# A change to a kernel

A Trainium2 kernel in Tile for eight cores. Each change is traced through the code before it is run; then its result is given, and at the end why.

## The inputs

From the reference program:

~~~python
kernel_name = 'mk_conv_seq_d2_conv_nchw512_f4ee38'
~~~

The reference program's inputs, by name, type and shape, before any split over the cores:

~~~text
x: bfloat16 [8, 512, 32, 32]
L0_conv_gn_weight: bfloat16 [512]
L0_conv_gn_bias: bfloat16 [512]
L0_conv_w_qkv: bfloat16 [1536, 512]
L0_conv_b_qkv: bfloat16 [1536]
L0_conv_w_proj: bfloat16 [512, 512]
L0_conv_b_proj: bfloat16 [512]
L1_conv_gamma: bfloat16 [512]
L1_conv_beta: bfloat16 [512]
L1_conv_q_w: bfloat16 [512, 512]
L1_conv_q_b: bfloat16 [512]
L1_conv_k_w: bfloat16 [512, 512]
L1_conv_k_b: bfloat16 [512]
L1_conv_v_w: bfloat16 [512, 512]
L1_conv_v_b: bfloat16 [512]
L1_conv_p_w: bfloat16 [512, 512]
L1_conv_p_b: bfloat16 [512]
~~~

## The kernel

This version passes the check below.

~~~python
from collections import deque
from contextlib import ExitStack
from concourse import bass, mybir
from concourse.libnrt import PhysicalAddress, logical_to_physical_core_id
from concourse.kernels.custom_comms.operand import get_peer_info
ET = mybir.EngineType
AF = mybir.ActivationFunctionType
OP = mybir.AluOpType
BF = mybir.dt.bfloat16
F32 = mybir.dt.float32
I32 = mybir.dt.int32
T = 1024
C = 512
LIM_LO = 2.0 ** -40
LIM_HI = 2.0 ** 40
def input_shard_spec():
    eight = ("core_a", "core_b", "hbm")
    return {"x": (eight, None, None, None), "L0_conv_w_proj": (eight, None), "L1_conv_k_w": (None, eight), "L1_conv_p_w": (eight, None)}
def make_identity(nc, t):
    nc.gpsimd.memset(t, 1.0)
    nc.gpsimd.affine_select(out=t, in_=t, pattern=[[-1, 128]], compare_op=OP.is_equal, fill=0.0, base=0, channel_multiplier=1)
def make_blocks(nc, t, size, value):
    n = 128 // size
    v = t.rearrange("p (g i) -> p g i", i=size)
    nc.gpsimd.memset(t, value)
    nc.gpsimd.affine_select(out=v, in_=v, pattern=[[-size, n], [0, size]], compare_op=OP.is_ge, fill=0.0, base=0, channel_multiplier=1)
    nc.gpsimd.affine_select(out=v, in_=v, pattern=[[size, n], [0, size]], compare_op=OP.is_ge, fill=0.0, base=size - 1, channel_multiplier=-1)
def kernel(tc, ins, outs):
    nc = tc.nc
    out = outs[0]
    ov = out.rearrange("b (ct p) h w -> p b ct (h w)", p=128)
    x_d = ins["x"].rearrange("b (ct p) h w -> p (b ct) (h w)", p=128)
    CH = 256
    NCH = T // CH
    with ExitStack() as es:
        const = es.enter_context(tc.tile_pool(name="const", bufs=1))
        work = es.enter_context(tc.tile_pool(name="work", bufs=1))
        pp = es.enter_context(tc.tile_pool(name="pp", bufs=4))
        pc = es.enter_context(tc.tile_pool(name="pc", bufs=2))
        small = es.enter_context(tc.tile_pool(name="small", bufs=4))
        psS = es.enter_context(tc.tile_pool(name="psS", bufs=3, space=bass.MemoryType.PSUM))
        psM = es.enter_context(tc.tile_pool(name="psM", bufs=2, space=bass.MemoryType.PSUM))
        es.enter_context(tc.manual_schedule(engines={ET.PE, ET.DVE, ET.Activation}))
        x = work.tile([128, 4, T], BF, name="x")
        for ct in range(4):
            (nc.sync if ct % 2 == 0 else nc.scalar).dma_start(out=x[:, ct], in_=x_d[:, ct])
        bq = ins["L0_conv_b_qkv"].rearrange("(hp h2 three j) -> three hp h2 j", h2=2, three=3, j=64)
        GW, GB, BQ, BP, GAM, BET, QB, VB2, PB, BV = range(10)
        names = {GW: "L0_conv_gn_weight", GB: "L0_conv_gn_bias", BP: "L0_conv_b_proj", GAM: "L1_conv_gamma", BET: "L1_conv_beta",
                 QB: "L1_conv_q_b", VB2: "L1_conv_v_b", PB: "L1_conv_p_b"}
        rows_a = const.tile([12, 128], BF, name="rows_a")
        rows_b = const.tile([28, 128], BF, name="rows_b")
        def load_vec(eng, i):
            dst = rows_a[4 * i:4 * i + 4, :] if i < 3 else rows_b[4 * i - 12:4 * i - 8, :]
            if i in names:
                eng.dma_start(out=dst, in_=ins[names[i]].rearrange("(a b) -> a b", b=128))
            else:
                eng.dma_start(out=dst.rearrange("a (h2 j) -> a h2 j", h2=2), in_=bq[0 if i == BQ else 2])
        load_vec(nc.sync, GW)
        load_vec(nc.sync, GB)
        load_vec(nc.sync, BQ)
        wr = work.tile([128, 4, C], BF, name="wr")
        nc.sync.dma_start(out=wr[:], in_=ins["L0_conv_w_qkv"].rearrange("(h x) c -> x h c", x=192)[0:128, 0:4])
        own = work.tile([128, C], BF, name="own")
        ownp = work.tile([64, C], BF, name="ownp")
        pid = nc.sync.partition_id()
        wown = ins["L0_conv_w_qkv"]
        nc.sync.dma_start(out=own[0:64], in_=wown[bass.ds(pid * 192 + 128, 64), :])
        nc.sync.dma_start(out=own[64:128], in_=wown[bass.ds((pid // 2) * 192 + (pid % 2) * 64 + 768, 64), :])
        nc.sync.dma_start(out=ownp[:], in_=ins["L0_conv_w_proj"][:, :])
        warm = const.tile([128, 512], BF, name="warm")
        nc.vector.memset(warm[:], 0.0)
        warmx = const.tile([128, 1], F32, name="warmx")
        nc.scalar.activation(warmx[:], warm[:, 0:1], AF.Exp)
        ident = const.tile([128, 128], BF, name="ident")
        make_identity(nc, ident[:])
        m16 = const.tile([128, 128], F32, name="m16")
        make_blocks(nc, m16[:], 16, 1.0 / 16)
        mhalf = const.tile([128, 4], F32, name="mhalf")
        nc.gpsimd.memset(mhalf[:], -0.5)
        m64 = const.tile([128, 128], F32, name="m64")
        make_blocks(nc, m64[:], 64, 1.0 / 64 / T)
        ones = const.tile([128, 128], BF, name="ones")
        nc.gpsimd.memset(ones[:], 1.0)
        mine = const.tile([128, 640], BF, name="mine")
        nc.gpsimd.memset(mine[:, 512:640], 0.0)
        vt = [work.tile([128, 8, 65], BF, name=f"vt{i}") for i in range(8)]
        for sb in range(8):
            nc.gpsimd.memset(vt[sb][:, :, 64:65], 1.0)
        def spin(n):
            ps = psS.tile([128, 512], F32, tag="S", name="spin")
            for i in range(n):
                nc.tensor.matmul(ps[:], lhsT=warm[:, 0:128], rhs=warm[:], start=True, stop=True)
        mine_a = work.tile([128, 4, 192], BF, name="mine_a", tag="r_L1_conv_q_w")
        every_a = work.tile([128, 8, 4 * 192], BF, name="every_a")
        ea = every_a[:].rearrange("p r (ct i) -> p r ct i", i=192)
        wT = [work.tile([128, 4, C], BF, name=f"wT{k}") for k in range(2)]
        wpT = work.tile([128, 4, C], BF, name="wpT")
        def flip_w(hp):
            ps = psS.tile([128, 2, 4, 128], BF, tag="S", name="tps")
            for e in range(2):
                for ct in range(4):
                    nc.tensor.transpose(ps[:, e, ct], wr[:, 2 * hp + e, ct * 128:(ct + 1) * 128], ident[:])
            def evac():
                for k in range(2):
                    nc.scalar.copy(wT[k][:, :, hp * 128:hp * 128 + 128].rearrange("p ct (e j) -> p e ct j", e=2), ps[:, :, :, 64 * k:64 * k + 64])
            return evac
        def flip_own():
            ps = psS.tile([128, 4, 192], BF, tag="S", name="ops")
            for ct in range(4):
                nc.tensor.transpose(ps[:, ct, 0:128], own[:, ct * 128:(ct + 1) * 128], ident[:])
                nc.tensor.transpose(ps[:, ct, 128:192], ownp[:, ct * 128:(ct + 1) * 128], ident[:64, :64])
            nc.scalar.copy(mine_a[:], ps[:])
        def gather_a():
            with tc.collective(replica_groups=[list(range(8))], shared_outs=[every_a[:]], sems=1) as cg:
                cg.remote_dma_broadcast_einops(every_a[:], mine_a[:].rearrange("p a b -> p (a b)"), remote_sem=cg.sems[0], repeat="R p f -> S p R f")
                cg.wait_inc(cg.sems[0], 16, acquire=[every_a[:]])
            for k in range(2):
                nc.gpsimd.tensor_copy(wT[k][:, :, 256:512].rearrange("p ct (h i) -> p ct h i", h=4),
                                      ea.rearrange("p (h k) ct i -> p k ct h i", k=2)[:, k, :, :, 64:128])
            nc.gpsimd.tensor_copy(wpT[:].rearrange("p ct (r i) -> p ct r i", r=8), ea[:, :, :, 128:192].rearrange("p r ct i -> p ct r i"))
        def affine(st, w, b):
            g = psM.tile([128, 4, 2], F32, tag="m", name="gps")
            gf = g[:].rearrange("p a b -> p (a b)")
            nc.tensor.matmul(gf, lhsT=m16[:], rhs=st[:].rearrange("p a b -> p (a b)"), start=True, stop=True)
            nc.tensor.transpose(vps[:], rows_a[:], ident[:12, :12])
            var = small.tile([128, 4], F32, name="var")
            gs = small.tile([128, 4, 2], F32, name="gs")
            nc.vector.tensor_copy(gs[:], g[:])
            nc.vector.tensor_tensor(var[:], gs[:, :, 0], gs[:, :, 0], OP.mult)
            nc.vector.tensor_tensor(var[:], gs[:, :, 1], var[:], OP.subtract)
            rs = small.tile([128, 4], F32, name="rs")
            nc.vector.tensor_scalar(var[:], in0=var[:], scalar1=0.0, scalar2=1e-5, op0=OP.max, op1=OP.add)
            nc.gpsimd.tensor_tensor(rs[:], var[:], mhalf[:, 0:4], OP.pow)
            late()
            flip_own()
            spin(4)
            nc.vector.tensor_copy(va[:].rearrange("p a b -> p (a b)"), vps[:])
            a = small.tile([128, 4], F32, name="a_g1")
            d = small.tile([128, 4], F32, name="d_g1")
            mw = small.tile([128, 4], F32, name="mw")
            nc.vector.tensor_tensor(mw[:], gs[:, :, 0], w, OP.mult)
            nc.vector.tensor_tensor(a[:], rs[:], w, OP.mult)
            nc.vector.tensor_tensor(d[:], rs[:], mw[:], OP.mult)
            nc.vector.tensor_tensor(d[:], b, d[:], OP.subtract)
            return a, d
        st1 = const.tile([128, 4, 2], F32, name="st1")
        junk = work.tile([128, T], BF, name="junk")
        va = const.tile([128, 3, 4], F32, name="va")
        vps = psM.tile([128, 12], BF, tag="m", name="vps")
        nc.scalar.activation(junk[:], x[:, 1], AF.Identity, scale=1.0 / T, accum_out=st1[:, 1, 0:1])
        nc.scalar.activation(junk[:], x[:, 1], AF.Square, scale=1.0 / 32, accum_out=st1[:, 1, 1:2])
        half3 = small.tile([128, 2], F32, name="half3")
        nc.scalar.activation(junk[:, 0:512], x[:, 3, 0:512], AF.Identity, scale=1.0 / T, accum_out=half3[:, 0:1])
        nc.scalar.activation(junk[:, 0:512], x[:, 3, 0:512], AF.Square, scale=1.0 / 32, accum_out=half3[:, 1:2])
        bs = {ct: small.tile([128, 2, 6], F32, name=f"bs{ct}") for ct in (0, 2, 3)}
        ag = {ct: small.tile([128, 2], F32, name=f"ag{ct}") for ct in (0, 2, 3)}
        m2 = small.tile([128, 1], F32, name="m2")
        def bn(ct, k):
            nc.vector.bn_stats(bs[ct][:, k], x[:, ct, k * 512:(k + 1) * 512])
        def agg(ct):
            nc.vector.bn_aggr(ag[ct][:], bs[ct][:].rearrange("p a b -> p (a b)"))
        def moments(ct):
            nc.vector.tensor_copy(st1[:, ct, 0:1], ag[ct][:, 0:1])
            nc.vector.scalar_tensor_tensor(st1[:, ct, 1:2], in0=ag[ct][:, 0:1], scalar=ag[ct][:, 0:1], in1=ag[ct][:, 1:2], op0=OP.mult, op1=OP.add)
        bn(0, 0)
        bn(0, 1)
        bn(2, 0)
        agg(0)
        bn(2, 1)
        moments(0)
        nc.vector.bn_stats(bs[3][:, 0], x[:, 3, 512:1024])
        agg(2)
        nc.vector.bn_aggr(ag[3][:], bs[3][:, 0])
        moments(2)
        nc.vector.scalar_tensor_tensor(m2[:], in0=ag[3][:, 0:1], scalar=ag[3][:, 0:1], in1=ag[3][:, 1:2], op0=OP.mult, op1=OP.add)
        nc.vector.scalar_tensor_tensor(st1[:, 3, 0:1], in0=ag[3][:, 0:1], scalar=0.5, in1=half3[:, 0:1], op0=OP.mult, op1=OP.add)
        nc.vector.scalar_tensor_tensor(st1[:, 3, 1:2], in0=m2[:], scalar=0.5, in1=half3[:, 1:2], op0=OP.mult, op1=OP.add)
        spin(12)
        flip_w(0)()
        late = flip_w(1)
        a1, d1 = affine(st1, va[:, GW], va[:, GB])
        gather_a()
        wks = work.tile([128, 4, 64], BF, name="wks")
        wps = work.tile([64, C], BF, name="wps")
        def load_w(name):
            t = work.tile([128, 4, C], BF, name="r_" + name)
            nc.sync.dma_start(out=t[:], in_=ins[name].rearrange("(ot p) c -> p ot c", p=128))
            return t
        for i in (BET, GAM, QB, VB2, BV, BP, PB):
            load_vec(nc.sync, i)
        w_qr = load_w("L1_conv_q_w")
        nc.sync.dma_start(out=wks[:], in_=ins["L1_conv_k_w"].rearrange("(ot p) c -> p ot c", p=128))
        nc.sync.dma_start(out=wps[:], in_=ins["L1_conv_p_w"][:, :])
        w_vr = load_w("L1_conv_v_w")
        h = work.tile([128, 4, T], BF, name="h")
        for th in range(2):
            cols = slice(th * 512, (th + 1) * 512)
            for ct in range(3):
                nc.vector.tensor_scalar(h[:, ct, cols], in0=x[:, ct, cols], scalar1=a1[:, ct:ct + 1], scalar2=d1[:, ct:ct + 1], op0=OP.mult, op1=OP.add)
            nc.scalar.activation(h[:, 3, cols], x[:, 3, cols], AF.Identity, scale=a1[:, 3:4], bias=d1[:, 3:4])
        q = [work.tile([128, T], BF, name=f"q{i}") for i in range(4)]
        k_ = [work.tile([128, T], BF, name=f"k{i}") for i in range(4)]
        aT = work.tile([128, 8, C], BF, name="aT")
        a_ = work.tile([128, 4, T], BF, name="a_")
        rall = const.tile([128, 72], F32, name="rall")
        rl0 = rall[:, 0:64].rearrange("p (a b) -> p a b", b=4)
        rl1 = rall[:, 64:72].rearrange("p (a b) -> p a b", b=2)
        rls = []
        def g_qk(hp, w, th):
            dst = (q if w == 0 else k_)[hp]
            ps = psM.tile([128, 512], F32, tag="m", name="qps")
            for ct in range(4):
                nc.tensor.matmul(ps[:], lhsT=wT[w][:, ct, hp * 128:(hp + 1) * 128], rhs=h[:, ct, th * 512:(th + 1) * 512], start=ct == 0, stop=ct == 3)
                if ct < 3:
                    yield
            if w == 1 and hp == 0:
                nc.scalar.copy(dst[:, th * 512:(th + 1) * 512], ps[:])
            elif w == 1:
                nc.vector.tensor_copy(dst[:, th * 512:(th + 1) * 512], ps[:])
            else:
                nc.vector.tensor_scalar(dst[:, th * 512:(th + 1) * 512], in0=ps[:], scalar1=va[:, BQ, hp:hp + 1], scalar2=None, op0=OP.add)
        def g_v(sb):
            ps = psM.tile([128, 512], F32, tag="m", name="vps2")
            for ct in range(4):
                nc.tensor.matmul(ps[:], lhsT=h[:, ct, sb * 128:(sb + 1) * 128], rhs=ea[:, :, ct, 0:64], start=ct == 0, stop=ct == 3)
                if ct < 3:
                    yield
            nc.vector.tensor_copy(vt[sb][:, :, 0:64], ps[:].rearrange("p (a b) -> p a b", b=64))
        def score(g):
            hp, th, sb = g // 16, g % 16 // 8, g % 8
            if g % 8 == 0:
                P[hp, th] = pp.tile([128, 2, 8, 512], BF, tag="P", name="P")
            S = psS.tile([128, 2, 512], F32, tag="S", name="S")
            for e in range(2):
                nc.tensor.matmul(S[:, e], lhsT=k_[hp][64 * e:64 * e + 64, sb * 128:(sb + 1) * 128],
                                 rhs=q[hp][64 * e:64 * e + 64, th * 512:(th + 1) * 512], start=True, stop=True)
            nc.scalar.activation(P[hp, th][:, :, sb], S[:], AF.Exp, scale=0.125)
        def g_av(hp, e, half):
            head = 2 * hp + e
            ps = psM.tile([128, 4, 65], F32, tag="m", name="avps")
            for i in range(4):
                for sb in range(8):
                    nc.tensor.matmul(ps[:, i], lhsT=P[hp, half][:, e, sb, i * 128:(i + 1) * 128], rhs=vt[sb][:, head], start=sb == 0, stop=sb == 7)
                if i < 3:
                    yield
            r = rl0[:, 2 * head + half]
            nc.vector.reciprocal(r, ps[:, :, 64])
            nc.vector.tensor_tensor(aT[:, half * 4:half * 4 + 4, head * 64:head * 64 + 64], ps[:, :, 0:64],
                                    r.unsqueeze(2).broadcast_to([128, 4, 64]), OP.mult)
        P = {}
        qk_half = lambda *a: list(g_qk(*a))
        v_proj = lambda *a: list(g_v(*a))
        attend = lambda *a: list(g_av(*a))
        def flip(hp, half, act=False):
            tp = psM.tile([128, 512], BF, tag="m", name="atp")
            for i in range(4):
                nc.tensor.transpose(tp[:, i * 128:(i + 1) * 128], aT[:, half * 4 + i, hp * 128:(hp + 1) * 128], ident[:])
            (nc.scalar.copy if act else nc.vector.tensor_copy)(a_[:, hp, half * 512:(half + 1) * 512], tp[:])
        every = work.tile([128, 8, 640], BF, name="every")
        M_t = work.tile([128, 4, C], BF, name="M", tag="wr")
        M = [M_t[:, 0:2], M_t[:, 2:4]]
        brow = const.tile([1, 2, C], BF, name="brow")
        vec = const.tile([128, 7, 4], F32, name="vec")
        vecb = const.tile([128, 7, 4], BF, name="vecb")
        raw = const.tile([128, 2, 4, 64], BF, name="raw")
        wpsT = const.tile([128, 4, 64], BF, name="wpsT")
        def vectors():
            ps = psM.tile([128, 28], BF, tag="m", name="vps2")
            nc.tensor.transpose(ps[:], rows_b[:], ident[:28, :28])
            nc.vector.tensor_copy(vec[:].rearrange("p a b -> p (a b)"), ps[:])
            nc.vector.tensor_copy(vecb[:].rearrange("p a b -> p (a b)"), ps[:])
        def col(i):
            return vec[:, i - 3]
        def colb(i, ct):
            return vecb[:, i - 3, ct:ct + 1]
        def flip_p():
            ps = psM.tile([128, 4, 64], BF, tag="m", name="pps")
            for mt in range(4):
                nc.tensor.transpose(ps[:, mt], wps[:, mt * 128:(mt + 1) * 128], ident[:64, :64])
            nc.vector.tensor_copy(wpsT[:], ps[:])
        def g_fold(i, l, r):
            ps = psM.tile([128, 4, 64], F32, tag="m", name="fps")
            for cb in range(4):
                for ot in range(4):
                    nc.tensor.matmul(ps[:, cb], lhsT=l[:, ot, cb * 128:(cb + 1) * 128], rhs=r[:, ot], start=ot == 0, stop=ot == 3)
                if cb % 2 == 0:
                    yield
            nc.vector.tensor_copy(raw[:, i], ps[:])
            nc.vector.tensor_tensor(mine[:, 256 * i:256 * i + 256].rearrange("p (a b) -> p a b", b=64), ps[:],
                                    col(GAM).unsqueeze(2).broadcast_to([128, 4, 64]), OP.mult)
        def fold_bias():
            ps = psM.tile([1, 2, 64], F32, tag="m", name="rps")
            for i, (b, w) in enumerate(((QB, wks), (VB2, wpsT))):
                for ct in range(4):
                    nc.tensor.matmul(ps[:, i], lhsT=colb(b, ct), rhs=w[:, ct], start=ct == 0, stop=False)
                for ct in range(4):
                    nc.tensor.matmul(ps[:, i], lhsT=colb(BET, ct), rhs=raw[:, i, ct], start=False, stop=ct == 3)
            nc.vector.tensor_copy(mine[0:1, 512:640], ps[:].rearrange("p a b -> p (a b)"))
        def gather():
            with tc.collective(replica_groups=[list(range(8))], shared_outs=[every[:]], sems=1) as cg:
                cg.remote_dma_broadcast_einops(every[:], mine[:], remote_sem=cg.sems[0], repeat="R p f -> S p R f")
                cg.wait_inc(cg.sems[0], 16, acquire=[every[:]])
        b0 = const.tile([128, 4], F32, name="b0")
        b1 = const.tile([128, 4], F32, name="b1")
        ub = const.tile([128, 4], F32, name="ub")
        def carried():
            ps = psM.tile([128, 4], F32, tag="m", name="bps")
            for ob in range(4):
                for ct in range(4):
                    nc.tensor.matmul(ps[:, ob:ob + 1], lhsT=wpT[:, ct, ob * 128:(ob + 1) * 128], rhs=colb(BV, ct), start=ct == 0, stop=ct == 3)
            nc.vector.tensor_tensor(b0[:], ps[:], col(BP), OP.add)
        def spread():
            for i in range(2):
                nc.gpsimd.tensor_copy(M[i][:].rearrange("p ct (r i) -> p r ct i", i=64), every[:, :, 128 * i:128 * i + 128].rearrange("p r (ct i) -> p r ct i", i=64))
            nc.gpsimd.tensor_copy(brow[:].rearrange("p b (r i) -> p r b i", i=64), every[0:1, :, 512:640].rearrange("p r (b i) -> p r b i", i=64))
        def gathered_bias():
            ps = psM.tile([128, 2, 4], F32, tag="m", name="gbps")
            for i in range(2):
                for cb in range(4):
                    nc.tensor.matmul(ps[:, i, cb:cb + 1], lhsT=brow[:, i, cb * 128:(cb + 1) * 128], rhs=ones[0:1, 0:1], start=True, stop=True)
            nc.vector.tensor_tensor(ub[:], ps[:, 0], col(GAM), OP.mult)
            nc.vector.tensor_tensor(b1[:], ps[:, 1], col(PB), OP.add)
        for w in range(2):
            qk_half(0, w, 0)
        qk_half(0, 1, 1)
        qk = lambda *a: ("b", lambda: g_qk(*a))
        vp = lambda sb: ("b", lambda: g_v(sb))
        av = lambda *a: ("b", lambda: g_av(*a))
        fd = lambda *a: ("b", lambda: g_fold(*a))
        fl = lambda hp, half: ("s", lambda: flip(hp, half))
        def publish():
            fold_bias()
            gather()
            spread()
        order = deque([
            qk(0, 0, 1), vp(0), vp(1), vp(2), vp(3), vp(4), qk(1, 0, 0), qk(1, 1, 0), vp(5), qk(1, 1, 1), vp(6), vp(7), qk(1, 0, 1),
            av(0, 0, 0), av(0, 1, 0), qk(2, 0, 0), qk(2, 1, 0), av(0, 0, 1), fl(0, 0), av(0, 1, 1), qk(2, 1, 1),
            av(1, 0, 0), fl(0, 1), qk(2, 0, 1), av(1, 1, 0), av(1, 0, 1), fl(1, 0), qk(3, 0, 0), qk(3, 1, 0), av(1, 1, 1), qk(3, 1, 1), ("s", vectors),
            av(2, 0, 0), fl(1, 1), qk(3, 0, 1), av(2, 1, 0), ("s", flip_p), av(2, 0, 1), fd(0, w_qr, wks), fl(2, 0), av(2, 1, 1), fd(1, w_vr, wpsT), fl(2, 1),
            av(3, 0, 0), ("s", publish), av(3, 1, 0), ("s", carried)])
        smalls, state = deque(), dict(now=None, done=0, fresh=True)
        def step():
            while state["now"] is None:
                if not order:
                    return False
                kind, f = order.popleft()
                if kind == "s":
                    smalls.append(f)
                else:
                    state.update(now=f(), done=0)
            if next(state["now"], 0) is None:
                state["done"] += 1
            else:
                state.update(now=None, fresh=False)
            return True
        quota, spent = 0.0, 0
        total = 4 * sum(kind == "b" for kind, _ in order)
        for g0 in range(0, 64, 3):
            for g in range(g0, min(g0 + 3, 64)):
                score(g)
                quota += 70 / 30 if g < 30 else (total - 70) / 34
            state["fresh"] = True
            while spent < quota and step():
                spent += 1
                if smalls and state["now"] is not None and (state["done"] == 3 or state["fresh"] and state["done"] <= 2):
                    smalls.popleft()()
        while step() or smalls:
            while smalls:
                smalls.popleft()()
        x1 = work.tile([128, 4, T], BF, name="x1")
        xb = work.tile([128, 4, T], BF, name="xb", tag="x")
        h2 = work.tile([128, 4, T], BF, name="h2", tag="h")
        u = work.tile([128, 4, T], BF, name="u", tag="aT")
        sAB = const.tile([128, 4, 2, 2], F32, name="sAB")
        pr = {}
        added = {(1, 1), (2, 1), (3, 1)}
        def proj(ob, th, cts, addx=False):
            if (ob, th) not in pr:
                if (ob, th) == (1, 1):
                    pr[ob, th] = psM.tile([128, 512], F32, tag="m", name="pps")[:]
                elif th:
                    pr[ob, th] = psS.tile([128, 512], F32, tag="S", name="pps")[:]
                else:
                    both = psS.tile([128, 2, 512], F32, tag="S", name="pps")
                    pr[ob, th], pr[ob + 1, th] = both[:, 0], both[:, 1]
            cols = slice(th * 512, (th + 1) * 512)
            if addx:
                nc.tensor.matmul(pr[ob, th], lhsT=ident[:], rhs=x[:, ob, cols], start=True, stop=False)
            for ct in cts:
                nc.tensor.matmul(pr[ob, th], lhsT=wpT[:, ct, ob * 128:(ob + 1) * 128], rhs=a_[:, ct, cols], start=ct == 0 and (ob, th) not in added, stop=ct == 3)
        def finish0(ob, th, mode=0):
            cols = slice(th * 512, (th + 1) * 512)
            sa, sb = sAB[:, ob, th, 0:1], sAB[:, ob, th, 1:2]
            if mode == 2:
                nc.scalar.activation(x1[:, ob, cols], pr[ob, th], AF.Identity, bias=b0[:, ob:ob + 1], accum_out=sa)
                nc.scalar.activation(junk[:, cols], pr[ob, th], AF.Square, bias=b0[:, ob:ob + 1], accum_out=sb)
                return
            nc.vector.scalar_tensor_tensor(x1[:, ob, cols], in0=pr[ob, th], scalar=b0[:, ob:ob + 1], in1=x[:, ob, cols], op0=OP.add, op1=OP.add, accum_out=sa)
            if mode == 1:
                nc.vector.scalar_tensor_tensor(junk[:, 0:512], in0=x1[:, ob, cols], scalar=1.0, in1=x1[:, ob, cols], op0=OP.mult, op1=OP.mult, accum_out=sb)
            else:
                nc.scalar.activation(junk[:, cols], x1[:, ob, cols], AF.Square, accum_out=sb)
        rs2 = {}
        def stats2(o):
            g = psM.tile([128, 2, 2], F32, tag="m", name="gps2")
            for th in range(2):
                nc.tensor.matmul(g[:], lhsT=m64[:], rhs=sAB[:, o:o + 2, th], start=th == 0, stop=th == 1)
            gs = small.tile([128, 2, 2], F32, name="gs2")
            nc.vector.tensor_copy(gs[:], g[:])
            var = small.tile([128, 2], F32, name="var2")
            nc.vector.tensor_tensor(var[:], gs[:, :, 0], gs[:, :, 0], OP.mult)
            nc.vector.tensor_tensor(var[:], gs[:, :, 1], var[:], OP.subtract)
            rs = small.tile([128, 2], F32, name="rs2")
            nc.vector.tensor_scalar(var[:], in0=var[:], scalar1=0.0, scalar2=1e-5, op0=OP.max, op1=OP.add)
            nc.gpsimd.tensor_tensor(rs[:], var[:], mhalf[:, 0:2], OP.pow)
            for i in range(2):
                rs2[o + i] = gs[:, i, 0:1], rs[:, i:i + 1]
        def apply2(ob):
            m, rs = rs2[ob]
            for th in range(2):
                cols = slice(th * 512, (th + 1) * 512)
                nc.vector.tensor_scalar(h2[:, ob, cols], in0=x1[:, ob, cols], scalar1=m, scalar2=rs, op0=OP.subtract, op1=OP.mult)
        for ob in range(2):
            proj(ob, 0, (0, 1, 2))
        flip(3, 0)
        attend(3, 0, 1)
        proj(0, 0, (3,))
        proj(1, 0, (3,))
        finish0(0, 0)
        finish0(1, 0)
        attend(3, 1, 1)
        proj(2, 0, (0, 1, 2, 3))
        proj(3, 0, (0, 1, 2, 3))
        flip(3, 1, act=True)
        finish0(2, 0)
        finish0(3, 0)
        proj(1, 1, (0, 1, 2), addx=True)
        proj(0, 1, (0, 1, 2))
        proj(1, 1, (3,))
        proj(0, 1, (3,))
        finish0(0, 1, 1)
        finish0(1, 1, 2)
        proj(2, 1, (0, 1, 2, 3), addx=True)
        stats2(0)
        finish0(2, 1, 2)
        proj(3, 1, (0, 1, 2, 3), addx=True)
        finish0(3, 1, 2)
        gathered_bias()
        spin(2)
        apply2(0)
        apply2(1)
        ut = {}
        def u_part(cb, th, cts):
            if (cb, th) not in ut:
                if cb < 3:
                    if (cb, 0) not in ut:
                        both = psS.tile([128, T], F32, tag="S", name="ups")
                        ut[cb, 0], ut[cb, 1] = both[:, 0:512], both[:, 512:1024]
                else:
                    ut[cb, th] = psM.tile([128, 512], F32, tag="m", name="ups2")[:]
            for ct in cts:
                nc.tensor.matmul(ut[cb, th], lhsT=M[ct // 2][:, ct % 2, cb * 128:(cb + 1) * 128], rhs=h2[:, ct, th * 512:(th + 1) * 512], start=ct == 0, stop=ct == 3)
        def u_all(cbs, cts):
            for cb in cbs:
                for th in range(2):
                    u_part(cb, th, cts)
        def u_out(cb, th, eng):
            cols = slice(th * 512, (th + 1) * 512)
            if eng == 0:
                nc.scalar.activation(u[:, cb, cols], ut[cb, th], AF.Identity, bias=ub[:, cb:cb + 1], scale=col(GAM)[:, cb:cb + 1])
            else:
                nc.vector.tensor_scalar(u[:, cb, cols], in0=ut[cb, th], scalar1=col(GAM)[:, cb:cb + 1], scalar2=ub[:, cb:cb + 1], op0=OP.mult, op1=OP.add)
        u_all((0, 1, 2), (0,))
        stats2(2)
        u_all((0, 1, 2), (1,))
        apply2(2)
        u_all((3,), (0, 1))
        apply2(3)
        u_all((0, 1, 2, 3), (2,))
        for cb in (3, 0, 1, 2):
            for th in range(2):
                u_part(cb, th, (3,))
            for th in range(2):
                u_out(cb, th, th)
        vn = [work.tile([128, C], BF, name=f"vn{i}", tag=f"vt{i}") for i in range(8)]
        def vn_proj(sb):
            ps = psM.tile([128, 512], F32, tag="m", name="nps")
            for ct in range(4):
                nc.tensor.matmul(ps[:], lhsT=h2[:, ct, sb * 128:(sb + 1) * 128], rhs=every[:, :, 256 + ct * 64:320 + ct * 64], start=ct == 0, stop=ct == 3)
            if sb % 2:
                nc.vector.tensor_copy(vn[sb][:], ps[:])
            else:
                nc.scalar.copy(vn[sb][:], ps[:])
        scale2 = float(C) ** -0.5
        grp = T // CH
        def scores1(ci, Pc, sg):
            S = psS.tile([128, grp, CH], F32, tag="S", name="S1")
            for i in range(grp):
                sb = sg * grp + i
                for ct in range(4):
                    nc.tensor.matmul(S[:, i], lhsT=h2[:, ct, sb * 128:(sb + 1) * 128], rhs=u[:, ct, ci * CH:(ci + 1) * CH], start=ct == 0, stop=ct == 3)
            nc.scalar.activation(Pc[:, sg * grp:(sg + 1) * grp], S[:], AF.Exp, scale=scale2)
        recv = [pp.tile([128, 8, 4, CH], BF, tag="P", name="recv") for _ in range(NCH)]
        flag = const.tile([1, 8], I32, name="flag")
        flags = const.tile([1, 8, 8], I32, name="flags")
        nc.gpsimd.memset(flag[:], 0)
        ccs = ExitStack()
        cc = ccs.enter_context(tc.collective(replica_groups=[list(range(8))], shared_outs=[r[:] for r in recv] + [flags[:]], sems=2 * NCH + 4))
        ys = [work.tile([128, 4, CH], BF, name=f"y{ci}", tag=f"q{ci}") for ci in range(NCH)]
        def send(ci):
            cols = slice(ci * CH, (ci + 1) * CH)
            rv = recv[ci]
            y = ys[ci]
            last = ci + 1 == NCH
            groups = [(ob, ob + 1) for ob in range(4)] if last else [(0, 2), (2, 3), (3, 4)] if ci + 2 == NCH else [(0, 2), (2, 4)]
            s0 = 2 * ci + last
            for arm in tc.SwitchCoreId([ET.Pool, ET.SP], n=128):
                rank = arm.logical % 8
                PA = lambda l: PhysicalAddress.from_phys(logical_to_physical_core_id(l, arm.node_id_4), node_id=arm.node_id_4)
                dst = PA(arm.logical - rank)
                if rank:
                    p = get_peer_info(arm.pa, dst)
                    for i, (o0, o1) in enumerate(groups):
                        cc.remote_dma(rv[:, rank, o0:o1], y[:, o0:o1], remote_sem=cc.sems[s0 + i], pid=p.peer_pid, routing_id=p.peer_routing_id, dma_engine_mask=p.peer_dma_mask)
                else:
                    if ci == 0:
                        cc.wait_entry_barrier(synchronizes=[])
                    tot = sum(get_peer_info(PA(arm.logical + j), dst).peer_dma_mask.bit_count() for j in range(1, 8))
                    for i, (o0, o1) in enumerate(groups):
                        if not last or i == 0:
                            for a, b in groups if last else [(o0, o1)]:
                                nc.sync.dma_start(out=ov[:, 0, a:b, cols], in_=y[:, a:b])
                        cc.wait_inc(cc.sems[s0 + i], tot, acquire=[rv[:, :, o0:o1]])
                        for ob in range(o0, o1):
                            nc.sync.dma_start(out=ov[:, 1:8, ob, cols], in_=rv[:, 1:8, ob])
        def rowsum1(Pc):
            lp = psS.tile([128, 2], F32, tag="S", name="lps")
            for i in range(2):
                for sb in range(8):
                    nc.tensor.matmul(lp[:, i:i + 1], lhsT=Pc[:, sb, i * 128:(i + 1) * 128], rhs=ones[:, 0:1], start=sb == 0, stop=sb == 7)
            r = rl1[:, len(rls)]
            rls.append(r)
            nc.vector.reciprocal(r, lp[:])
            dg = small.tile([128, 2, 128], BF, name="dg", bufs=2)
            for i in range(2):
                nc.vector.tensor_scalar(dg[:, i], in0=ident[:], scalar1=r[:, i:i + 1], scalar2=None, op0=OP.mult)
            return dg
        def spread1(dg):
            ps = psS.tile([128, CH], F32, tag="S", name="rbps")
            nc.tensor.matmul(ps[:], lhsT=ones[:], rhs=dg[:].rearrange("p a b -> p (a b)"), start=True, stop=True)
            rl = small.tile([128, CH], F32, name="rl", bufs=2)
            nc.scalar.copy(rl[:], ps[:])
            return rl
        def raise_flag():
            hi = small.tile([128, 1], F32, name="hi")
            nc.vector.tensor_reduce(hi[:], rall[:], axis=mybir.AxisListType.X, op=OP.max)
            lo = small.tile([128, 1], F32, name="lo")
            nc.vector.tensor_reduce(lo[:], rall[:], axis=mybir.AxisListType.X, op=OP.min)
            ok = small.tile([128, 1], F32, name="ok")
            nc.vector.tensor_scalar(ok[:], in0=lo[:], scalar1=LIM_LO, scalar2=None, op0=OP.is_ge)
            nc.vector.scalar_tensor_tensor(ok[:], in0=hi[:], scalar=LIM_HI, in1=ok[:], op0=OP.is_le, op1=OP.mult)
            bad = small.tile([128, 1], BF, name="bad")
            nc.vector.tensor_scalar(bad[:], in0=ok[:], scalar1=-1.0, scalar2=1.0, op0=OP.mult, op1=OP.add)
            return bad
        def send_flag(bad):
            ps = psS.tile([1, 1], F32, tag="S", name="badps")
            nc.tensor.matmul(ps[:], lhsT=bad[:], rhs=ones[:, 0:1], start=True, stop=True)
            nc.vector.tensor_copy(flag[:, 0:1], ps[:])
        def attend1(ci, Pc, rl, ob, mid=None):
            ps = psM.tile([128, CH], F32, tag="m", name="ops")
            for sb in range(8):
                nc.tensor.matmul(ps[:], lhsT=vn[sb][:, ob * 128:(ob + 1) * 128], rhs=Pc[:, sb], start=sb == 0, stop=sb == 7)
            if mid is not None:
                rl = spread1(mid)
            tmp = small.tile([128, CH], BF, name="tmp")
            nc.vector.tensor_tensor(tmp[:], ps[:], rl[:], OP.mult)
            nc.vector.tensor_tensor(ys[ci][:, ob], tmp[:], xb[:, ob, ci * CH:(ci + 1) * CH], OP.add)
            return rl
        Pc = [pc.tile([128, 8, CH], BF, tag="Pc", name="Pc")]
        for sb in range(4):
            vn_proj(sb)
        scores1(0, Pc[0], 0)
        scores1(0, Pc[0], 1)
        vn_proj(4)
        vn_proj(5)
        dg = rowsum1(Pc[0])
        vn_proj(6)
        vn_proj(7)
        rl = spread1(dg)
        for ob in range(4):
            nc.vector.tensor_scalar(xb[:, ob], in0=x1[:, ob], scalar1=b1[:, ob:ob + 1], scalar2=None, op0=OP.add)
        for ci in range(NCH):
            more = ci + 1 < NCH
            if more:
                Pc.append(pc.tile([128, 8, CH], BF, tag="Pc", name="Pc"))
                if ci + 2 < NCH:
                    scores1(ci + 1, Pc[ci + 1], 0)
            rl = attend1(ci, Pc[ci], rl, 0, None if more else dg)
            attend1(ci, Pc[ci], rl, 1)
            if ci + 2 == NCH:
                scores1(ci + 1, Pc[ci + 1], 0)
            if not more:
                send_flag(bad)
            if more and ci + 2 < NCH:
                scores1(ci + 1, Pc[ci + 1], 1)
            attend1(ci, Pc[ci], rl, 2)
            if ci + 2 == NCH:
                scores1(ci + 1, Pc[ci + 1], 1)
            elif more:
                dg = rowsum1(Pc[ci + 1])
            attend1(ci, Pc[ci], rl, 3)
            if ci + 2 == NCH:
                dg = rowsum1(Pc[ci + 1])
            elif more:
                rl = spread1(dg)
            if ci + 2 == NCH:
                bad = raise_flag()
            send(ci)
        cc.remote_dma_broadcast_einops(flags[:], flag[:], remote_sem=cc.sems[2 * NCH + 3], repeat="R p f -> S p R f")
        cc.wait_inc(cc.sems[2 * NCH + 3], 16, acquire=[flags[:]])
        ccs.close()
        anybad = const.tile([1, 1], I32, name="anybad")
        nc.vector.tensor_reduce(anybad[:], flags[:].rearrange("p a b -> p (a b)"), axis=mybir.AxisListType.X, op=OP.max)
        def softmax_rows(S, scale):
            Sf = S[:].rearrange("p a b -> p (a b)")
            nm = small.tile([128, 1], F32, name="nm")
            nc.vector.tensor_reduce(nm[:], Sf, axis=mybir.AxisListType.X, op=OP.max)
            nc.vector.tensor_scalar(nm[:], in0=nm[:], scalar1=-scale, scalar2=None, op0=OP.mult)
            Pn = pc.tile([128, 8, 128], BF, tag="Pc", name="Pn")
            l = small.tile([128, 1], F32, name="lrow")
            nc.scalar.activation(Pn[:].rearrange("p a b -> p (a b)"), Sf, AF.Exp, scale=scale, bias=nm[:], accum_out=l[:])
            nc.vector.reciprocal(l[:], l[:])
            nc.vector.tensor_scalar(Pn[:], in0=Pn[:], scalar1=l[:], scalar2=None, op0=OP.mult)
            tp = psM.tile([128, 8, 128], BF, tag="m", name="ptp")
            for sb in range(8):
                nc.tensor.transpose(tp[:, sb], Pn[:, sb], ident[:])
            PT = pc.tile([128, 8, 128], BF, tag="Pc", name="PT")
            nc.vector.tensor_copy(PT[:], tp[:])
            return PT
        v = nc.values_load(anybad[0:1, 0:1], min_val=0, max_val=128)
        with tc.If(v > 0):
            x = work.tile([128, 4, T], BF, name="x", tag="x")
            h = work.tile([128, 4, T], BF, name="h", tag="h")
            for ct in range(4):
                nc.sync.dma_start(out=x[:, ct], in_=x_d[:, ct])
                nc.vector.tensor_scalar(h[:, ct], in0=x[:, ct], scalar1=a1[:, ct:ct + 1], scalar2=d1[:, ct:ct + 1], op0=OP.mult, op1=OP.add)
            q = [work.tile([128, T], BF, name=f"q{i}", tag=f"q{i}") for i in range(4)]
            k_ = [work.tile([128, T], BF, name=f"k{i}", tag=f"k{i}") for i in range(4)]
            vt = [work.tile([128, 8, 65], BF, name=f"vt{i}", tag=f"vt{i}") for i in range(8)]
            aT = work.tile([128, 8, C], BF, name="aT", tag="aT")
            for hp in range(4):
                for w in range(2):
                    for th in range(2):
                        qk_half(hp, w, th)
            for sb in range(8):
                v_proj(sb)
            for hp in range(4):
                for tb in range(8):
                    for e in range(2):
                        S = psS.tile([128, 2, 512], F32, tag="S", name="Sf")
                        for th in range(2):
                            nc.tensor.matmul(S[:, th], lhsT=q[hp][64 * e:64 * e + 64, tb * 128:(tb + 1) * 128],
                                             rhs=k_[hp][64 * e:64 * e + 64, th * 512:(th + 1) * 512], start=True, stop=True)
                        PT = softmax_rows(S, 0.125)
                        ps = psM.tile([128, 64], F32, tag="m", name="afps")
                        head = 2 * hp + e
                        for sb in range(8):
                            nc.tensor.matmul(ps[:], lhsT=PT[:, sb], rhs=vt[sb][:, head, 0:64], start=sb == 0, stop=sb == 7)
                        nc.vector.tensor_copy(aT[:, tb, head * 64:head * 64 + 64], ps[:])
                for half in range(2):
                    flip(hp, half)
            pr.clear()
            added.clear()
            for th in range(2):
                for ob in range(4):
                    proj(ob, th, (0, 1, 2, 3))
                    finish0(ob, th)
            h2 = work.tile([128, 4, T], BF, name="h2", tag="h")
            u = work.tile([128, 4, T], BF, name="u", tag="aT")
            xb = work.tile([128, 4, T], BF, name="xb", tag="x")
            vn = [work.tile([128, C], BF, name=f"vn{i}", tag=f"vt{i}") for i in range(8)]
            for o in (0, 2):
                stats2(o)
                for ob in (o, o + 1):
                    apply2(ob)
                    nc.vector.tensor_scalar(xb[:, ob], in0=x1[:, ob], scalar1=b1[:, ob:ob + 1], scalar2=None, op0=OP.add)
            ut.clear()
            for cb in range(4):
                for th in range(2):
                    u_part(cb, th, (0, 1, 2, 3))
                for th in range(2):
                    u_out(cb, th, th)
            for sb in range(8):
                vn_proj(sb)
            yf = [work.tile([128, 2, 4, 256], BF, name=f"yf{half}", tag=("r_L1_conv_q_w", "r_L1_conv_v_w")[half]) for half in range(2)]
            for tb in range(8):
                S = psS.tile([128, 2, 512], F32, tag="S", name="Sf")
                for th in range(2):
                    for ct in range(4):
                        nc.tensor.matmul(S[:, th], lhsT=u[:, ct, tb * 128:(tb + 1) * 128], rhs=h2[:, ct, th * 512:(th + 1) * 512], start=ct == 0, stop=ct == 3)
                PT = softmax_rows(S, scale2)
                for ob in range(4):
                    ps = psM.tile([128, 128], F32, tag="m", name="ofps")
                    for sb in range(8):
                        nc.tensor.matmul(ps[:], lhsT=vn[sb][:, ob * 128:(ob + 1) * 128], rhs=PT[:, sb], start=sb == 0, stop=sb == 7)
                    nc.vector.tensor_tensor(yf[tb // 4][:, tb % 4 // 2, ob, tb % 2 * 128:tb % 2 * 128 + 128], ps[:], xb[:, ob, tb * 128:(tb + 1) * 128], OP.add)
            rf = [pp.tile([128, 8, 4, 256], BF, tag="P", name="rf") for _ in range(4)]
            with tc.collective(replica_groups=[list(range(8))], shared_outs=[r[:] for r in rf], sems=4) as cf:
                for i in range(4):
                    cf.remote_dma_broadcast_einops(rf[i][:].rearrange("p r a b -> p r (a b)"), yf[i // 2][:, i % 2].rearrange("p a b -> p (a b)"),
                                                   remote_sem=cf.sems[i], repeat="R p f -> S p R f")
                for i in range(4):
                    cf.wait_inc(cf.sems[i], 16, acquire=[rf[i][:]])
            for i in range(4):
                for ob in range(4):
                    nc.sync.dma_start(out=ov[:, :, ob, i * 256:(i + 1) * 256], in_=rf[i][:, :, ob])
~~~

## The check

Each version is built for the chip and then run in the instruction-level simulator with its race detector on. The run must end, and the outputs must be finite and agree with the reference within bounds. A version can fail by a data race, a semaphore race, a deadlock, NaN or inf, wrong values, a read of memory that it has not written, or a refusal by the build. The simulator fills memory that was never written with NaN and refuses most reads of bytes that still belong to an earlier tile. Tile gives a tile its slot at its first write; tiles of one tag take their slots in the order in which the code first writes them, while other ready work may be reordered; a deadlock over slots is found when the kernel is built. The race detector takes semaphore waits and drains, with what follows from them, as order. Queue order serves between TensorE's matmuls and transposes, except in the row-tile case below; on another engine it does not order a compute instruction's write after an earlier compute instruction's read, whatever the distance. It also counts as data races, when nothing orders them, two engines on one PSUM bank and 32-partition quadrant, reads included; two matmuls from different row tiles of one tiling mode into one bank and quadrant; and two Pool instructions in which different Q7 cores both read or both write the same 16 partitions, the cores being counted from each operand's start partition. A wait on an engine's compute instruction covers its earlier compute instructions. Most reads of SBUF or PSUM bytes last written under another tensor's name are refused, padding included.

## Change 1, to the kernel above

~~~diff
--- before.py
+++ after.py
@@ -336,8 +336,8 @@
         order = deque([
             qk(0, 0, 1), vp(0), vp(1), vp(2), vp(3), vp(4), qk(1, 0, 0), qk(1, 1, 0), vp(5), qk(1, 1, 1), vp(6), vp(7), qk(1, 0, 1),
             av(0, 0, 0), av(0, 1, 0), qk(2, 0, 0), qk(2, 1, 0), av(0, 0, 1), fl(0, 0), av(0, 1, 1), qk(2, 1, 1),
-            av(1, 0, 0), fl(0, 1), qk(2, 0, 1), av(1, 1, 0), av(1, 0, 1), fl(1, 0), qk(3, 0, 0), qk(3, 1, 0), av(1, 1, 1), qk(3, 1, 1), ("s", vectors),
-            av(2, 0, 0), fl(1, 1), qk(3, 0, 1), av(2, 1, 0), ("s", flip_p), av(2, 0, 1), fd(0, w_qr, wks), fl(2, 0), av(2, 1, 1), fd(1, w_vr, wpsT), fl(2, 1),
+            av(1, 0, 0), fl(0, 1), ("s", vectors), qk(2, 0, 1), av(1, 1, 0), av(1, 0, 1), fl(1, 0), qk(3, 0, 0), ("s", flip_p), qk(3, 1, 0), av(1, 1, 1), qk(3, 1, 1),
+            av(2, 0, 0), fl(1, 1), qk(3, 0, 1), av(2, 1, 0), av(2, 0, 1), fd(0, w_qr, wks), fl(2, 0), av(2, 1, 1), fd(1, w_vr, wpsT), fl(2, 1),
             av(3, 0, 0), ("s", publish), av(3, 1, 0), ("s", carried)])
         smalls, state = deque(), dict(now=None, done=0, fresh=True)
         def step():
@@ -363,8 +363,10 @@
             state["fresh"] = True
             while spent < quota and step():
                 spent += 1
-                if smalls and state["now"] is not None and (state["done"] == 3 or state["fresh"] and state["done"] <= 2):
+                if smalls and state["now"] is not None and state["fresh"] and state["done"] <= 1:
                     smalls.popleft()()
+            if smalls and (state["now"] is None or state["done"] == 3):
+                smalls.popleft()()
         while step() or smalls:
             while smalls:
                 smalls.popleft()()
@@ -528,9 +530,8 @@
                         cc.wait_entry_barrier(synchronizes=[])
                     tot = sum(get_peer_info(PA(arm.logical + j), dst).peer_dma_mask.bit_count() for j in range(1, 8))
                     for i, (o0, o1) in enumerate(groups):
-                        if not last or i == 0:
-                            for a, b in groups if last else [(o0, o1)]:
-                                nc.sync.dma_start(out=ov[:, 0, a:b, cols], in_=y[:, a:b])
+                        for a, b in ([[(0, 1), (1, 2), (2, 3)], [], [(3, 4)], []][i] if last else [(o0, o1)]):
+                            nc.sync.dma_start(out=ov[:, 0, a:b, cols], in_=y[:, a:b])
                         cc.wait_inc(cc.sems[s0 + i], tot, acquire=[rv[:, :, o0:o1]])
                         for ob in range(o0, o1):
                             nc.sync.dma_start(out=ov[:, 1:8, ob, cols], in_=rv[:, 1:8, ob])
~~~

### Trace

1. The diff, hunk by hunk.
 - Hunk 1 alters `order`. `("s", vectors)` goes from after `qk(3, 1, 1)` to before `qk(2, 0, 1)`. `("s", flip_p)` goes from after `av(2, 1, 0)` to before `qk(3, 1, 0)`. It touches `rows_b`, `vec`, `vecb`, `wps`, `wpsT` and tag "m" of `psM` (2 slots).
 - Hunk 2 alters when a small is popped: inside the step loop only if `fresh` and `done <= 1`, plus at most one after the loop if `now is None` or `done == 3`.
 - Hunk 3 alters `send`: the last chunk's local stores are split over i=0 and i=2. It touches `ov[:, 0]`, `ys[3]`, the SP queue and the `cc.sems[s0 + i]` waits.

2. Do the big items move? The order of the "b" entries is the same after the edit, and `total` counts 37 of them, so 148. `spent` and `quota` are computed as before. Popping a small never changes `spent`, so each generator step still falls after the same score. The `pp` slots (4 of tag "P") depend only on the av steps, so their reuse distance is unchanged. Only the smalls shift.

3. Number the bigs from 0. Each takes four steps, except the two `g_fold` items: `if cb % 2 == 0: yield` gives two yields and an end, so three steps.
 - 17 is av(0,0,1) and 20 is av(1,0,0). 21 is qk(2,0,1), at steps 85-88. 24 is qk(3,0,0), at 97-100. 25 is qk(3,1,0), from 101. 29 is qk(3,0,1), from 117.
 - fd(0) has steps 129-131, av(2,1,1) 132-135, fd(1) 136-138, av(3,0,0) 139-142 and av(3,1,0) 143-146.
 - Smalls are queued when the next big is fetched: fl(0,0) at step 73, fl(0,1) and vectors at 85, fl(1,0) at 97, flip_p at 101, fl(1,1) at 117, fl(2,0) at 132, fl(2,1) at 139, publish at 143. carried is queued when `order` runs empty.

4. Group ends. For the first ten groups the quota is 7 per group, giving 70. After that each score adds 78/34 = 2.294, or 6.88 per group, so `spent` ends at 77, 84, 91, 98, 105, 112, 119, 126, 132, 139, 146, and then the last group. Rounding of 70/30 could make 70 into 71, but no small is queued yet, and 76.88 still ends at 77.

5. Are `vectors` and `flip_p` popped before the folds? By hand:
 - Group to 77: fl(0,0) is queued at 73, `fresh` is already False, the end has done=1, so no pop.
 - To 84: the first step has done=2, no pop; at the end `now` is None, so fl(0,0) pops.
 - To 91: step 85 has done=1 and fresh, so fl(0,1) pops; the end has done=3, so vectors pops.
 - To 98: the end has done=2, nothing. To 105: done=1, nothing.
 - To 112: `now` is None, so fl(1,0) pops.
 - To 119: step 113 has done=1 and fresh, so flip_p pops; the end has done=3, so fl(1,1) pops.
 - To 132: the end has done=1, so fl(2,0) stays. To 139: done=1, it stays.
 - To 146: `now` is None, so fl(2,0) pops.
 - Last group: `step()` returns False after queuing carried, and fl(2,1) pops.
 - The tail `while smalls` pops publish, then carried.
 fd(0) starts at 129 and its evacuation reads `col(GAM)`; `vec` was written after step 91. fd(1) starts at 136 and reads `wpsT`, written at step 113. Both writes come first in program order.

6. Does each flip see a complete `aT`? `step` fetches a small only once the previous big has ended. fl(0,1) needs bigs 17 and 18; fl(1,0) needs 20 and 22; fl(1,1) needs 23 and 26, and is fetched after 28. fl(2,0) needs 28 and 30, and fl(2,1) needs 31 and 33. All are earlier. The later flips still land before `proj(ob, 0, (0, 1, 2))`, because the drain loop empties `smalls` before that code.

7. publish and carried now come in the tail. `fold_bias` reads `raw[:, 0]` and `raw[:, 1]`, ready by step 138, and `vecb`. `carried` reads `wpT` from `gather_a` and `vecb`; `b0` is first read by `finish0`, later. M shares tag "wr", whose last reader was `flip_w`, long before.

8. Could the two "m" slots deadlock? An open big holds one across yields, and a small needs the second. Pops with an open big are fl(0,1) in big 21, vectors in 22, flip_p in 28 and fl(1,1) in 29: one small per open big, each evacuated by its own DVE copy. Even a strict rotation of slots never needs the open one. The scores between a pop and the big's continuation use `psS`. A transpose clears bits only in its own bank, and two live tiles hold different banks, so the open sum in big 22, `ps[:, i]` of `g_av`, survives.

9. Are the sources of the moved reads loaded? `rows_b` has 28 rows, filled by seven `load_vec` calls (i = 3 to 9, four rows each), all traced before. `wps` is loaded by `nc.sync.dma_start(out=wps[:], ...)`, traced behind `w_qr`, which must wait for `mine_a` (same tag) to be released by `gather_a`. Could PE waiting in flip_p block that? `gather_a` needs only `flip_own`, already earlier on PE, and `vp(0)` already waits for the same gather through `ea`. No cycle. The DMA-to-PE wait comes from Tile's tracking.

10. `send` for ci=3. groups = (0,1),(1,2),(2,3),(3,4). The table gives i=0 → (0,1),(1,2),(2,3), i=1 → none, i=2 → (3,4), i=3 → none. All four blocks of `ov[:, 0, :, 768:1024]` are stored once, and the list has four entries for four i. For ci=2 `last` is False, giving [(o0, o1)] for each of three groups, as before. The conditional binds to the whole indexed list, so `[i]` is never evaluated out of range.

11. Does a store behind a wait create a hang? The (3,4) store follows the waits for i=0 and i=1. Those counts come from ranks 1-7's `cc.remote_dma`, which do not depend on rank 0's local stores. Each wait still compares its own sem with the same `tot`. The stores hit batch 0, while the received data goes to `ov[:, 1:8]`, so they are disjoint. `ys[3]` is complete after the fourth `attend1`, before `send(3)`, and has no later writer until the fallback block, whose dependencies are traced. Shapes are [128, 1, 256] on both sides, as in the former per-group stores.

12. Weighing. The riskiest new access is fd(1)'s read of `wpsT` under the slower popping rule. It is closed by the pop at step 113 (`fresh` and `done <= 1`), 23 steps ahead; `vec` is 38 steps ahead of fd(0). The store split covers every block. No fault was found, so the forecast is that the version passes.

Verdict before the run: it passes the check (chance of passing: 94 in 100).

### Result

The version passed the check.

## Why change 1 passed

A near version read memory that it had not written, or went out of bounds:

~~~text
concourse.bass_interp.WorkerFailure: Worker process crashed during simulation: 1 (exit code 1), 2 (exit code 1), 3 (exit code 1), 4 (exit code 1), 5 (exit code 1), 6 (exit code 1), 7 (exit code 1), 8 (exit code 1)
Worker 1 raised RuntimeError: Attempt to read data for sbuf tensor wpsT_327 (id: 72) accessed memory that's uninitialized
(The other workers' errors are in this exception's `raised`, and on stderr.)
~~~

From that version to this one:

~~~diff
--- before.py
+++ after.py
@@ -337,6 +337,6 @@
             qk(0, 0, 1), vp(0), vp(1), vp(2), vp(3), vp(4), qk(1, 0, 0), qk(1, 1, 0), vp(5), qk(1, 1, 1), vp(6), vp(7), qk(1, 0, 1),
             av(0, 0, 0), av(0, 1, 0), qk(2, 0, 0), qk(2, 1, 0), av(0, 0, 1), fl(0, 0), av(0, 1, 1), qk(2, 1, 1),
-            av(1, 0, 0), fl(0, 1), qk(2, 0, 1), av(1, 1, 0), av(1, 0, 1), fl(1, 0), qk(3, 0, 0), qk(3, 1, 0), av(1, 1, 1), qk(3, 1, 1), ("s", vectors),
-            av(2, 0, 0), fl(1, 1), qk(3, 0, 1), av(2, 1, 0), ("s", flip_p), av(2, 0, 1), fd(0, w_qr, wks), fl(2, 0), av(2, 1, 1), fd(1, w_vr, wpsT), fl(2, 1),
+            av(1, 0, 0), fl(0, 1), ("s", vectors), qk(2, 0, 1), av(1, 1, 0), av(1, 0, 1), fl(1, 0), qk(3, 0, 0), ("s", flip_p), qk(3, 1, 0), av(1, 1, 1), qk(3, 1, 1),
+            av(2, 0, 0), fl(1, 1), qk(3, 0, 1), av(2, 1, 0), av(2, 0, 1), fd(0, w_qr, wks), fl(2, 0), av(2, 1, 1), fd(1, w_vr, wpsT), fl(2, 1),
             av(3, 0, 0), ("s", publish), av(3, 1, 0), ("s", carried)])
         smalls, state = deque(), dict(now=None, done=0, fresh=True)
~~~

The easiest place to break was `g_fold`'s read of `wpsT`. `wpsT` is written only by `nc.vector.tensor_copy(wpsT[:], ps[:])` in `flip_p`, and the read in `fd(1, w_vr, wpsT)` runs at steps 136-138. The new rule pops only at `state["fresh"] and state["done"] <= 1`, or once after a group if `now` is None or `done == 3`.

In this version `flip_p` is queued at step 101 and popped at 113, and `vectors` is queued at 85 and popped after 91. Both precede the folds, the first of which starts at 129.

The near version has the same pop rule but the old `order`, where `flip_p` stood after `av(2, 1, 0)` and is queued at 125. Group ends 126, 132 and 139 find `done` at 2, 1 and 1, and no step from 125 to 139 is both fresh and at `done <= 1`. So `flip_p` would first pop after 146, and fd(1) reads `wpsT` before any write. The message names that tensor: "sbuf tensor wpsT_327 ... uninitialized". The old rule's `state["done"] == 3` inside the loop would have popped it at 127.

The deciding rule, no read before the first write, comes from the checker and the message; the order comes from the code.

The trace in hindsight. Step 5 decided it: its hand run of group ends and pops puts `flip_p` at 113, ahead of fd(1) at 136, and `vectors` after 91, ahead of fd(0) at 129. The counts of steps 2 to 4 recompute: 37 big items, three steps for each fold, 146 steps in all against `total` 148. Two details are false, and neither changes the verdict. Step 8 names an open sum in big 22, but `g_av` yields only after all eight `sb` matmuls of one `ps[:, i]`, so no sum is open when `vectors` pops there. The sums left open under a small are those of `g_qk` in bigs 21 and 29, and the separate banks protect them. Step 11 treats each `cc.wait_inc` as a wait that the (3,4) store follows, but the call only declares the count and holds no engine. In rank 0's arm what waits for the count is each later read of `rv`, the DMA into `ov[:, 1:8]`, so these counts can hold the (3,4) store when it stands behind such a DMA on the SP queue.

The pass also settles the doubts of step 8 (two "m" slots), step 9 (SP loads behind the gather) and steps 10 and 11 (the split local stores). Step 9 leaned on dependency tracking that the printed lines do not show. What the passing run does not show is behaviour on a chip (not run).

To carry over. When a change alters when queued helper work is popped in a build-time interleaving, recount the step at which each producer pops and compare it with the first step of its consumer, here `flip_p` against the fold that reads `wpsT`.
